# A change to a kernel

A Trainium2 kernel in raw Bass. Each change is traced through the code before it is run; then its result is given, and at the end why.

## The kernel

This version passes the check below. Parts that the changes do not touch are left out, as marked.

~~~python
import concourse.bass as bass
from concourse import mybir
from contextlib import ExitStack
def binary_conv_then_gated_ssm_block(
    nc: bass.Bass,
    x_d: bass.AP,
    conv_k_d: bass.AP,
    w1_d: bass.AP,
    w2_d: bass.AP,
    lsa_d: bass.AP,
    A_d: bass.AP,
    d_w_d: bass.AP,
# ... lines 13 to 20 left out
):
    fp32 = mybir.dt.float32
    bf16 = mybir.dt.bfloat16
    fp16 = mybir.dt.float16
    ALU = mybir.AluOpType
    ACT = mybir.ActivationFunctionType
    AX = mybir.AxisListType.X
    P = 128
    NB, H, W, C = x_d.shape
    HW = H * W
    NJ = C // P
    GS = C // 32
    RS = 16
    NS = H // RS
    SP = RS * W
    NT = SP // P
    TG = NT // 2
    TP = TG * P
    RT = TP // W
    HB = RT // 2 * W
# ... lines 41 to 43 left out
    PACK = 64.0
    HALF = (PACK + 1) / 2
    ROUND = 1.5 * 2 ** 23 * PACK
# ... lines 47 to 49 left out
    GI = min(P // NST, NB)
    NGRP = NB // GI
    NPQ = HW // P
    TC = SP
    NQB = -(-NT // 4)
    EPS = 1e-5
    assert HB * 2 == TP and NT % 2 == 0 and NB % GI == 0
    x1_d = nc.dram_tensor("x1_scratch", (NB, NJ, P, HW), fp32, kind="Internal").ap()
    feat_d = nc.dram_tensor("feat_scratch", (2, NB, HW), fp32, kind="Internal").ap()
    ssm_d = nc.dram_tensor("ssm_scratch", (2, NB, HW), fp32, kind="Internal").ap()
    y_d = nc.dram_tensor("y_scratch", (NB, HW), fp32, kind="Internal").ap()
    gate_d = nc.dram_tensor("gate_scratch", (3, NB, HW), bf16, kind="Internal").ap()
    ctx = ExitStack()
    with ctx:
        def sb(name, shape, dt=fp32):
            return ctx.enter_context(nc.sbuf_tensor(name, shape, dt))
        def pb(name, shape, dt=fp32):
            return ctx.enter_context(nc.psum_tensor(name, shape, dt))
        def sem(name):
            return ctx.enter_context(nc.semaphore(name))
        xt = sb("xt", [P, NJ, HW])
        xin = [sb(f"xin{b}", [P, NT, C]) for b in range(2)]
        xc = [sb(f"xc{b}", [P, NJ, SP]) for b in range(2)]
        signs_raw = sb("signs", [P, NJ * HP * WP], bf16)
        signs = signs_raw[:, :].rearrange("p (j h w) -> p j h w", j=NJ, h=HP)
# ... lines 75 to 81 stand in the diff
        kraw = sb("kraw", [P, NJ, 9])
# ... lines 83 to 88 stand in the diff
        xsum_p = sb("xsum_p", [P, NJ, 2 * NS])
        x1max_p = sb("x1max_p", [P, NJ, 2 * NS])
        x1sq_p = sb("x1sq_p", [P, NJ, NS])
        xsum = sb("xsum", [P, NJ])
        mean0 = sb("mean0", [P, NJ])
        nmean0 = sb("nmean0", [P, NJ])
        st = sb("st", [P, 16, NJ])
        fc_in = sb("fc_in", [P, NJ, 2])
        hid2 = sb("hid2", [NRED, 2])
        hid = sb("hid", [NRED, 1])
# ... lines 99 to 105 stand in the diff
        psum = pb("psum", [P, 8 * 512])
        bank = [psum[:, b * 1024:(b + 1) * 1024] for b in range(4)]
        turn = bank[0:2]
        max_ps = [bank[2][:, 0:512], bank[2][:, 512:1024]]
        sum_ps = [bank[3][:, 0:512], bank[3][:, 512:1024]]
        small = bank[3][:, 512:1024]
        grp_ps = turn[1][:, 1008:1008 + NJ]
# ... lines 113 to 118 stand in the diff
            return t[:, j, s * SP:(s + 1) * SP]
        NU = H2 // RT
        assert NU == NS
        def unit_part(j, u, part):
            p0 = part * H2 * W + u * TP
            return xt[:, j, p0:p0 + TP]
        def unit(j, u):
            return xt[:, j, :].rearrange("p (a n) -> p a n", a=2)[:, :, u * TP:(u + 1) * TP]
        scratch = xc[0][:, :, :].rearrange("p j n -> p (j n)").bitcast(fp16)
        packed, low_p, conv_up, conv_low = (
# ... lines 129 to 139 left out
        def hold(eng, done, value):
            eng.wait_ge(done, value)
            eng.sem_inc(holds, 1)
# ... lines 143 to 150 left out
        consts_made = sem("consts_made")
# ... lines 152 to 158 left out
        sign_steps = sem("sign_steps")
        signs_made = sem("signs_made")
        unpack_in = sem("unpack_in")
        unpack_steps = sem("unpack_steps")
# ... lines 163 to 169 stand in the diff
        st_steps = sem("st_steps")
        var_made = sem("var_made")
        ln_made = sem("ln_made")
        rstd_made = sem("rstd_made")
        fc_in_made = sem("fc_in_made")
        hid_made = sem("hid_made")
        hid_in = sem("hid_in")
        gate_made = sem("gate_made")
        gexp_in = sem("gexp_in")
# ... lines 179 to 192 stand in the diff
                             x_strips[i, s * SP:(s + 1) * SP, :].rearrange("(p t) c -> p t c", t=NT)
                             ).then_inc(strip_in[s % 2], 16)
            @block.sync
            def _(sp):
# ... lines 197 to 211 left out
                def image(i, more):
                    if more:
                        sp.wait_ge(turned, i * NTILE + NTILE)
                        load(sp, i + 1, 0)
                        load(sp, i + 1, 1)
                    for u in range(NU):
                        sp.wait_ge(added, i * NTILE + 4 * (u + 1))
                        for part in range(2):
# ... lines 220 to 239 stand in the diff
                steps(nc.gpsimd.memset(ident[:, :], 0.0))
                steps(nc.gpsimd.affine_select(out=ident[:, :], in_=ident[:, :], compare_op=ALU.not_equal, fill=1.0,
                                              base=0, pattern=[[-1, P]], channel_multiplier=1))
                steps(nc.gpsimd.memset(groups[:, :], 1.0))
                view = groups[:, :].rearrange("p (g c) -> p g c", c=GS)
                steps(nc.gpsimd.affine_select(out=view, in_=view, compare_op=ALU.is_ge, fill=0.0,
                                              base=0, pattern=[[-GS, P // GS], [0, GS]], channel_multiplier=1))
                steps(nc.gpsimd.affine_select(out=view, in_=view, compare_op=ALU.is_ge, fill=0.0,
# ... lines 248 to 276 stand in the diff
                        act.wait_ge(turned, i * NTILE + k + 1)
                        dst = strip(xt, j, s).rearrange("c (p t) -> c p t", t=NT)[:, :, g * TG:(g + 1) * TG]
                        src = turn[k % 2][:, 0:TP].rearrange("c (t p) -> c p t", t=TG)
                        nc.scalar.activation(dst, src, ACT.Identity,
                                             accum_out=xsum_p[:, j, 2 * s + g:2 * s + g + 1]).then_inc(evacuated, 1)
# ... lines 282 to 287 stand in the diff
                    def square(u):
                        act.wait_ge(added, i * NTILE + 4 * (u + 1))
                        for j in range(NJ):
                            if u or j:
                                act.wait_ge(squared, i * NU * NJ + u * NJ + j)
                            nc.scalar.activation(squares.rearrange("p (a n) -> p a n", a=2), unit(j, u),
                                                 ACT.Square, bias=nmean0[:, j:j + 1],
                                                 accum_out=x1sq_p[:, j, u:u + 1]).then_inc(squared, 1)
                    for u in range(NU):
                        for j in range(NJ):
                            k = 2 * u + j
                            act.wait_ge(convolved, i * (NU * NJ) + k + 1)
                            if k >= 2:
                                act.wait_ge(added, i * NTILE + 2 * k - 2)
                            nc.scalar.activation(packed[k % 2].rearrange("p (b n) -> p b n", b=2),
                                                 banks(turn[k % 2], HB), ACT.Identity, bias=border[:, j:j + 1],
                                                 accum_out=packsum_p[:, j, u:u + 1]).then_inc(unpack_in, 1)
                        if u:
                            square(u - 1)
                    square(NU - 1)
                    act.wait_ge(var_made, i + 1)
                    nc.scalar.activation(st[:, 6, :], st[:, 5, :], ACT.Ln).then_inc(ln_made, 1)
                    act.wait_ge(ln_made, i + 1)
                    nc.scalar.activation(st[:, 7, :], st[:, 6, :], ACT.Exp, scale=-0.5).then_inc(rstd_made, 1)
                    act.wait_ge(gexp_in, i + 1)
# ... lines 313 to 338 stand in the diff
                steps(nc.vector.tensor_reduce(border[:, :], kval[:, :, :], AX, ALU.add))
                steps(nc.vector.tensor_scalar(border[:, :], border[:, :], -HALF, None, ALU.mult))
                for j in range(NJ):
                    for t in range(9):
                        steps(nc.vector.tensor_scalar(taps[:, j, t, :], ident[:, :], kval[:, j, t:t + 1], None, ALU.mult))
                def sums_of_x(i):
                    dve.wait_ge(evacuated, i * NTILE + NTILE)
                    nc.vector.tensor_reduce(xsum[:, :], xsum_p[:, :, :], AX, ALU.add).then_inc(xsum_made, 1)
# ... lines 347 to 351 left out
                def compare(dst, rows_of, j, op1, v):
                    r0, r1 = rows_of
                    return nc.vector.tensor_scalar(dst, xt[:, j, r0 * W:r1 * W].rearrange("p (h w) -> p h w", w=W),
                                                   mean0[:, j:j + 1], v, ALU.is_ge, op1)
                def make_signs(i, u):
                    base = i * SIGN_STEPS + 2 * NJ + (NJ * u if u else -2 * NJ)
                    if u == 0:
                        for j in range(NJ):
                            compare(signs[:, j, 0:1, 1:1 + W], (H2 - 1, H2), j, ALU.mult, PACK).then_inc(sign_steps, 1)
                        for j in range(NJ):
                            dve.wait_ge(sign_steps, base + j + 1)
                            row = signs[:, j, 0:1, 1:1 + W]
                            nc.vector.tensor_scalar(row, row, 0.5, None, ALU.add)
                            compare(signs[:, j, HP - 1:HP, 1:1 + W], (H2, H2 + 1), j, ALU.add, PACK / 2
# ... lines 366 to 369 left out
                    for j in range(NJ):
                        compare(rows[j], (H2 + r0, H2 + r0 + RT), j, ALU.mult, PACK).then_inc(sign_steps, 1)
                    for j in range(NJ):
                        dve.wait_ge(sign_steps, base + j + 1)
                        last = nc.vector.scalar_tensor_tensor(
                            rows[j], xt[:, j, r0 * W:(r0 + RT) * W].rearrange("p (h w) -> p h w", w=W),
                            mean0[:, j:j + 1], rows[j], ALU.is_ge, ALU.add)
                    last.then_inc(signs_made, 1)
                def add_convolution(i, u, j):
                    k = 2 * u + j
# ... lines 380 to 393 stand in the diff
                        nc.vector.tensor_tensor_reduce(
                            out=px, in0=conv, in1=px, scale=1.0, scalar=-3.0e38, op0=ALU.add, op1=ALU.max,
                            accum_out=x1max_p[:, j, 2 * u + part:2 * u + part + 1]).then_inc(added, 1)
                def statistics(i):
                    steps = Steps(dve, st_steps, i * ST_STEPS)
                    m1, e2, d, var, rs, t = (st[:, k, :] for k in (2, 3, 4, 5, 7, 8))
                    dve.wait_ge(added, i * NTILE + NTILE)
                    steps(nc.vector.tensor_reduce(st[:, 9, :], x1max_p[:, :, :], AX, ALU.max))
                    dve.wait_ge(squared, i * (NS * NJ) + NS * NJ)
# ... lines 403 to 410 stand in the diff
                    steps(nc.vector.tensor_scalar(m1, st_ps[:, 0:NJ], 1.0 / (GS * HW), None, ALU.mult))
                    steps(nc.vector.tensor_scalar(e2, st_ps[:, NJ:2 * NJ], 1.0 / (GS * HW), None, ALU.mult))
                    steps(nc.vector.tensor_tensor(d, m1, mean0[:, :], ALU.subtract))
                    steps(nc.vector.tensor_tensor(d, d, d, ALU.mult))
                    steps(nc.vector.tensor_tensor(var, e2, d, ALU.subtract))
                    steps(nc.vector.tensor_scalar(var, var, 0.0, EPS, ALU.max, ALU.add))
                    dve.sem_inc(var_made, 1)
# ... lines 418 to 420 left out
                    steps(nc.vector.tensor_scalar(t, t, -0.5, 1.5, ALU.mult, ALU.add))
                    steps(nc.vector.tensor_tensor(rs, rs, t, ALU.mult))
                    steps(nc.vector.scalar_tensor_tensor(t, st[:, 0, :], 1.0 / HW, m1, ALU.mult, ALU.subtract))
                    steps(nc.vector.tensor_tensor(fc_in[:, :, 0], t, rs, ALU.mult))
                    steps(nc.vector.tensor_tensor(st[:, 10, :], st[:, 9, :], m1, ALU.subtract))
                    steps(nc.vector.tensor_tensor(fc_in[:, :, 1], st[:, 10, :], rs, ALU.mult))
                    dve.sem_inc(fc_in_made, 1)
                    dve.wait_ge(hid_made, i + 1)
                    steps(nc.vector.tensor_scalar(hid2[:, :], hid_ps, 0.0, None, ALU.max))
                    steps(nc.vector.tensor_tensor(hid[:, :], hid2[:, 0:1], hid2[:, 1:2], ALU.add))
                    dve.sem_inc(hid_in, 1)
                    dve.wait_ge(gate_made, i + 1)
                    steps(nc.vector.tensor_scalar(st[:, 11, :], gate_ps, -1.0, 80.0, ALU.mult, ALU.min))
                    dve.sem_inc(gexp_in, 1)
                    dve.wait_ge(gexp_made, i + 1)
                    steps(nc.vector.tensor_scalar(st[:, 13, :], st[:, 12, :], 1.0, None, ALU.add))
                    steps(nc.vector.reciprocal(st[:, 14, :], st[:, 13, :]))
                    steps(nc.vector.tensor_tensor(cur[:, 1, :], rs, st[:, 14, :], ALU.mult))
# ... lines 439 to 444 stand in the diff
                        last = nc.vector.tensor_scalar(xc[s % 2][:, j, :], strip(xt, j, s), cur[:, 0, j:j + 1],
                                                       cur[:, 1, j:j + 1], ALU.add, ALU.mult)
                    last.then_inc(gated, 1)
                def max_halves(i, s):
                    dve.wait_ge(gated, i * NS + s + 1)
                    nc.vector.tensor_tensor(xm[:, :], xc[s % 2][:, 0, :], xc[s % 2][:, 1, :], ALU.max).then_inc(maxed, 1)
                def reduce_blocks(i, s):
                    for q in range(NQB):
                        n = s * NQB + q
                        t0, t1 = 4 * q, min(4 * q + 4, NT)
                        dve.wait_ge(max_turned, i * (NQB * NS) + n + 1)
                        nc.vector.tensor_reduce(pmax[:, s, t0:t1],
                                                max_ps[n % 2][:, 0:(t1 - t0) * P].rearrange("p (t c) -> p t c", c=P),
                                                AX, ALU.max).then_inc(reduced, 1)
                sums_of_x(0)
                mean_of_x(0)
                def image(i, more):
                    make_signs(i, 0)
                    make_signs(i, 1)
                    for u in range(NU):
                        if u + 2 < NU:
                            make_signs(i, u + 2)
                        for j in range(NJ):
                            add_convolution(i, u, j)
                    statistics(i)
# ... lines 470 to 476 stand in the diff
                        reduce_blocks(i, s)
# ... lines 478 to 484 stand in the diff
                dve.sem_inc(feats_out, 1)
                with dve.Fori(0, NB - 1) as i:
                    image(i, True)
# ... lines 488 to 494 stand in the diff
                    for j in range(NJ):
                        for g in range(2):
                            k = 4 * s + 2 * j + g
                            if k >= 2:
                                pe.wait_ge(evacuated, i * NTILE + k - 1)
                            for t in range(TG):
                                last = nc.tensor.transpose(turn[k % 2][:, t * P:(t + 1) * P],
                                                           xin[b][:, g * TG + t, j * P:(j + 1) * P], ident[:, :])
                            last.then_inc(turned, 1)
                def group_sums(i):
                    pe.wait_ge(xsum_made, i + 1)
                    nc.tensor.matmul(grp_ps, groups[:, :], xsum[:, :], start=True, stop=True).then_inc(grp_made, 1)
                for s in range(NS):
                    turn_strip(0, s)
                group_sums(0)
                pe.wait_ge(taps_made, 4 + 9 * NJ)
                def image(i, more):
                    for u in range(NU):
                        pe.wait_ge(signs_made, i * NU + min(u + 2, NU))
                        for j in range(NJ):
                            k = 2 * u + j
                            if k >= 2:
                                pe.wait_ge(unpack_in, i * (NU * NJ) + k - 1)
                            for t in range(9):
                                dh, dw = divmod(t, 3)
                                for b in range(2):
                                    r = u * RT + b * (RT // 2) + dh
                                    moving = signs[:, j, r:r + RT // 2, dw:dw + W]
                                    last = nc.tensor.matmul(turn[k % 2][:, b * 512:b * 512 + HB], taps[:, j, t, :],
                                                            moving, start=t == 0, stop=t == 8)
                            last.then_inc(convolved, 1)
                    pe.wait_ge(sums_made, i + 1)
                    nc.tensor.matmul(st_ps, groups[:, :], st[:, 0:2, :].rearrange("p a j -> p (a j)"),
                                     start=True, stop=True).then_inc(st_made, 1)
                    pe.wait_ge(fc_in_made, i + 1)
                    for j in range(NJ):
                        last = nc.tensor.matmul(hid_ps, w1[:, j, :], fc_in[:, j, :], start=j == 0, stop=j == NJ - 1)
                    last.then_inc(hid_made, 1)
                    pe.wait_ge(hid_in, i + 1)
                    for j in range(NJ):
                        last = nc.tensor.matmul(gate_ps[:, j:j + 1], w2[:, j * P:(j + 1) * P], hid[:, :],
                                                start=True, stop=True)
                    last.then_inc(gate_made, 1)
                    def blocks_back(src, t0, t1, out):
                        for t in range(t0, t1):
# ... lines 540 to 566 stand in the diff
        flat = xt[:, :, :].rearrange("p j n -> p (j n)")
        def piece(k, n=SP, parts=P):
            return flat[0:parts, k * SP:k * SP + n]
        NQ = NB * NPQ
        assert NQ <= SP and NB * W <= SP
# ... lines 572 to 574 left out
        cm = [xm, hsum]
# ... lines 576 to 580 left out
        fpad = [xc[k][0:H, :, :].rearrange("p j n -> p (j n)")[:, 0:NB * WQ].rearrange("p (b w) -> p b w", w=WQ)
                for k in range(2)]
        s_out, y_in = (signs_raw[0:H, 2 * k * SP:2 * (k + 1) * SP].bitcast(fp32)[:, 0:NB * W] for k in range(2))
        assert NB * WQ <= NJ * SP
        split = xin[1][0:H, :, :].rearrange("p t c -> p (t c)").bitcast(bf16)[:, 0:3 * NB * W].rearrange(
# ... lines 586 to 613 left out
        IB = max(1, 512 // W)
        NSB = -(-NB // IB)
        with nc.Block() as block:
# ... lines 617 to 620 left out
            def evac_y(act, n):
# ... lines 622 to 624 left out
                nc.scalar.activation(yrow[n % 2].rearrange("p (b n) -> p b n", b=4),
                                     y_ps, ACT.Identity).then_inc(y_evac, 1)
            @block.sync
            def _(sp):
                sp.dma_start(pix[0].rearrange("p (b q) -> p b q", b=NB),
                             feat_d[0, :, :].rearrange("b (p q) -> p b q", p=P)).then_inc(feat_in, 16)
                sp.wait_ge(pads_made, 2)
                for k in range(2):
                    sp.dma_start(fpad[k][:, :, PAD:PAD + W],
                                 feat_d[k, :, :].rearrange("b (h w) -> h b w", w=W)).then_inc(conv_in, 16)
                sp.wait_ge(delta_go, 1)
                for k, t in ((0, pix[4]), (1, pix[1])):
                    sp.dma_start(ssm_d[k, :, :].rearrange("b (p q) -> p b q", p=P),
                                 t.rearrange("p (b q) -> p b q", b=NB)).then_inc(delta_out, 16)
                sp.wait_ge(delta_out, 32)
                for g in range(NGRP):
                    for c in range(NCH):
# ... lines 642 to 645 left out
                        for k, src in ((0, feat_d[0]), (1, ssm_d[0]), (2, ssm_d[1])):
# ... lines 647 to 662 left out
            def _(pool):
# ... lines 664 to 673 left out
                for n in range(NGRP * NCH):
# ... lines 675 to 678 left out
                    R = GI * NST
                    nc.gpsimd.tensor_scalar(bm[b][0:R], scan_in[b][0][0:R], scol[0:R, 1:2], scol[0:R, 2:3],
                                            ALU.mult, ALU.add).then_inc(bm_made, 1)
                    nc.gpsimd.tensor_scalar(cm[b][0:R], scan_in[b][0][0:R], scol[0:R, 3:4], scol[0:R, 4:5],
                                            ALU.mult, ALU.add).then_inc(cm_made, 1)
            @block.scalar
            def _(act):
                act.wait_ge(delta_steps, 3)
                nc.scalar.activation(pix[3], pix[2], ACT.Exp, scale=-1.0).then_inc(delta_act, 1)
                act.wait_ge(delta_steps, 4)
                nc.scalar.activation(pix[2], pix[4], ACT.Ln).then_inc(delta_act, 1)
                R = GI * NST
                act.wait_ge(p2_params, 16 * (5 * GI + 2))
                for n in range(NGRP * NCH):
# ... lines 693 to 696 left out
                    nc.scalar.activation(decay[b][0:R], scan_in[b][1][0:R], ACT.Exp,
                                         scale=scol[0:R, 0:1]).then_inc(decay_made, 1)
# ... lines 699 to 702 left out
                for b in range(NSB):
                    k = min(IB, NB - b * IB)
# ... lines 705 to 711 left out
            def _(dve):
# ... lines 713 to 719 left out
                steps(nc.vector.tensor_scalar(z, pix[0], dcol[:, 0:1], dcol[:, 1:2], ALU.mult, ALU.add))
# ... lines 721 to 723 left out
                steps(nc.vector.tensor_scalar(u, e, 1.0, None, ALU.add))
                dve.wait_ge(delta_act, 2)
                steps(nc.vector.tensor_scalar(u, u, -1.0, 2.0 ** -24, ALU.add, ALU.max))
# ... lines 727 to 729 left out
                steps(nc.vector.scalar_tensor_tensor(u, z, 0.0, u, ALU.max, ALU.add))
                steps(nc.vector.tensor_tensor(z, u, pix[0], ALU.mult))
                dve.sem_inc(delta_go, 1)
                dve.wait_ge(lsa_in, 16)
                dve.wait_ge(p2_consts, 5)
                for dh in range(KS):
                    for m in range(2 * KS):
# ... lines 737 to 741 left out
                        else:
                            dve.wait_ge(band_steps, n - 2 * KS + 1)
                            ins = nc.vector.scalar_tensor_tensor(
                                bands[:, dw, k, :], shifts[:, dh:dh + H], lsa[:, at:at + 1], bands[:, dw, k, :],
                                ALU.mult, ALU.add)
                        ins.then_inc(band_steps, 1)
                R = GI * NST
                steps = Steps(dve, scan_steps, 0)
                for n in range(NGRP * NCH):
# ... lines 751 to 758 left out
                    steps(nc.vector.tensor_tensor_scan(h, decay[b][0:R], dx,
                                                       0.0 if n % NCH == 0 else carry[0:R, :], ALU.mult, ALU.add))
# ... lines 761 to 765 left out
                steps(nc.vector.tensor_tensor(s_out, s_out, y_in, ALU.add))
# ... lines 767 to 772 left out
            def _(pe):
                def convolve(b):
                    k = min(IB, NB - b * IB)
                    out = s_bank[b // 2][0:H, (b % 2) * 512:(b % 2) * 512 + k * W]
                    for dw in range(KS):
                        for f in range(2):
                            last = nc.tensor.matmul(out, bands[:, dw, f, :], fpad[f][:, b * IB:b * IB + k, dw:dw + W],
                                                    start=dw == 0 and f == 0, stop=dw == KS - 1 and f == 1)
                    last.then_inc(s_made, 1)
                pe.wait_ge(band_steps, KS * 2 * KS)
                pe.wait_ge(conv_in, 16 * 2)
                R = GI * NST
                for n in range(NGRP * NCH):
# ... lines 786 to 788 left out
                    for q in range(4):
                        last = nc.tensor.matmul(y_ps[:, q, :], states[0:R, :],
                                                hs[n % 2][0:R, q * (TC // 4):(q + 1) * (TC // 4)],
                                                start=True, stop=True)
                    last.then_inc(y_made, 1)
# ... lines 794 to 796 left out
        NIT = NB // 2
        assert NB % 2 == 0
        slots = [flat[:, s * NJ * SP:(s + 1) * NJ * SP].rearrange("p (j n) -> p j n", j=NJ) for s in range(NS)]
        gate_rows = signs_raw[0:3, 0:NS * SP]
        BW = SP // 4
        def load_slot(sp, arrived, i, s):
            sp.dma_start(slots[s], x1_d[i, :, :, s * SP:(s + 1) * SP].rearrange("j c n -> c j n")
                         ).then_inc(arrived[s], 16)
            sp.dma_start(gate_rows[:, s * SP:(s + 1) * SP], gate_d[:, i, s * SP:(s + 1) * SP]
                         ).then_inc(arrived[s], 16)
        def broadcast_gate(dst, s):
            for b in range(4):
                last = nc.tensor.matmul(dst[:, b, :], ones3[:, :],
                                        gate_rows[:, s * SP + b * BW:s * SP + (b + 1) * BW], start=True, stop=True)
            return last
# ... lines 812 to 816 left out
        wsum = sb("wsum", [P, NB, 2 * NJ])
# ... lines 818 to 830 left out
        with nc.Block() as block:
            @block.sync
            def _(sp):
                for s in range(NS):
                    load_slot(sp, arrived3, 0, s)
                def step(it, more):
                    for n in range(NN):
                        if n < NS or more:
                            sp.wait_ge(u_made3, it * (2 * NN) + 2 * (n + 1) + U3)
                            load_slot(sp, arrived3, it * 2 + n // NS + 1, n % NS)
                if NIT > 1:
                    with sp.Fori(0, NIT - 1) as it:
# ... lines 843 to 845 left out
            def _(pe):
                with pe.Fori(0, NIT) as it:
# ... lines 848 to 852 left out
            def _(act):
                act.sem_inc(squared3, Q3)
                with act.Fori(0, NIT) as it:
                    for n in range(NN):
                        for j in range(NJ):
                            act.wait_ge(u_made3, it * (2 * NN) + 2 * n + j + 1 + U3)
                            u = xc[n % 2][:, j, :]
                            nc.scalar.activation(u, u, ACT.Square,
                                                 accum_out=g2_p[:, j, n % NS:n % NS + 1]).then_inc(squared3, 1)
# ... lines 862 to 864 left out
                nc.scalar.activation(bn[:, 5, :], bn[:, 4, :], ACT.Exp, scale=-0.5).then_inc(bn_exp, 1)
            @block.vector
            def _(dve):
                dve.sem_inc(u_made3, U3)
                with dve.Fori(0, NIT) as it:
                    for n in range(NN):
# ... lines 871 to 876 left out
                        for j in range(NJ):
                            dve.wait_ge(squared3, it * (2 * NN) + 2 * (n - 2) + j + 1 + Q3)
                            nc.vector.scalar_tensor_tensor(
                                fours(xc[n % 2][:, j, :]), fours(slots[s][:, j, :]), curs[:, h, j:j + 1],
                                gate_ps3[n % 2], ALU.add, ALU.mult,
                                accum_out=g1_p[:, j, s:s + 1]).then_inc(u_made3, 1)
                        if s == NS - 1:
                            dve.wait_ge(squared3, it * (2 * NN) + 2 * (n + 1) + Q3)
                            dve.wait_ge(u_made3, it * (2 * NN) + 2 * (n + 1) + U3)
                            for k, t in ((0, g1_p), (1, g2_p)):
                                nc.vector.tensor_reduce(bnsum[:, bass.ds(it * 2 + h, 1), k * NJ:(k + 1) * NJ],
                                                        t[:, :, :].rearrange("p (o j) s -> p o j s", o=1),
                                                        AX, ALU.add).then_inc(reduced3, 1)
                steps = Steps(dve, bn_steps, 0)
                dve.wait_ge(reduced3, 2 * NB)
                count = 1.0 / (NB * HW)
# ... lines 893 to 896 left out
                steps(nc.vector.tensor_reduce(bn[:, 0:2, :].rearrange("p a j -> p (a j)"),
                                              wsum[:, :, :].rearrange("p b k -> p k b"), AX, ALU.add))
# ... lines 899 to 902 left out
                steps(nc.vector.tensor_scalar(var, var, 0.0, EPS, ALU.max, ALU.add))
                dve.sem_inc(bn_var, 1)
# ... lines 905 to 907 left out
                steps(nc.vector.tensor_scalar(t, t, -0.5, 1.5, ALU.mult, ALU.add))
                steps(nc.vector.tensor_tensor(rs, rs, t, ALU.mult))
                scale, shift = bn[:, 6, :], bn[:, 7, :]
                steps(nc.vector.tensor_tensor(scale, rs, gammas[:, :], ALU.mult))
                steps(nc.vector.tensor_tensor(t, mean, scale, ALU.mult))
                steps(nc.vector.tensor_tensor(shift, betas[:, :], t, ALU.subtract))
                for j in range(NJ):
                    steps(nc.vector.tensor_scalar(par[:, :, NJ + j], par[:, :, NJ + j], scale[:, j:j + 1],
# ... lines 916 to 928 left out
        with nc.Block() as block:
            @block.sync
            def _(sp):
                for s in range(NS):
                    load_slot(sp, arrived4, 0, s)
                def step(it, more):
                    for n in range(NN):
                        i, s = it * 2 + n // NS, n % NS
                        sp.wait_ge(staged, it * (NN * TG) + (n + 1) * TG + E4)
                        sp.dma_start(out_strips[i, s * SP:(s + 1) * SP, :].rearrange("(p t) c -> p t c", t=NT),
                                     xin[n % 2][:, :, :]).then_inc(written[n % 2], 16)
                        if n < NS or more:
                            load_slot(sp, arrived4, i + 1, s)
                if NIT > 1:
                    with sp.Fori(0, NIT - 1) as it:
# ... lines 944 to 948 left out
            def _(pe):
# ... lines 950 to 956 left out
                def step(it, more):
                    for n in range(NN):
                        if n + 2 < NN or more:
                            spread(it, n + 2)
                        pe.wait_ge(x2_made, it * (2 * NN) + 2 * (n + 1) + X4)
                        for k in range(TG):
                            if k != 3:
                                pe.wait_ge(staged, it * (NN * TG) + n * TG + (k if k > 3 else k + 1))
                            for v in range(2):
                                for j in range(NJ):
                                    block_in = slots[n % NS][:, j, :].rearrange("c (p t) -> c t p", t=NT)[:, 2 * k + v, :]
                                    last = nc.tensor.transpose(
                                        out_ps[k % 4][:, v * C + j * P:v * C + (j + 1) * P], block_in, ident[:, :])
                            last.then_inc(turned4, 1)
                if NIT > 1:
                    with pe.Fori(0, NIT - 1) as it:
# ... lines 973 to 975 left out
            def _(act):
                act.sem_inc(staged, E4)
                for b in range(2):
                    act.sem_inc(written[b], W4)
                def relu(it, n):
                    h = n // NS % 2
                    for j in range(NJ):
                        act.wait_ge(u_made4, it * (2 * NN) + 2 * n + j + 1)
                        u = xc[n % 2][:, j, :]
                        nc.scalar.activation(u, u, ACT.Relu, bias=bn[:, 7, j:j + 1],
                                             scale=curs[:, h, NJ + j:NJ + j + 1]).then_inc(relu_made, 1)
                relu(0, 0)
                def step(it, more):
                    for n in range(NN):
                        if n + 1 < NN or more:
                            relu(it, n + 1)
                        act.wait_ge(written[n % 2], it * (16 * NS) + 16 * (n // 2) + W4)
                        for k in range(TG):
                            act.wait_ge(turned4, it * (NN * TG) + n * TG + k + 1)
                            nc.scalar.activation(xin[n % 2][:, 2 * k:2 * k + 2, :].rearrange("p t c -> p (t c)"),
                                                 out_ps[k % 4], ACT.Identity).then_inc(staged, 1)
                if NIT > 1:
                    with act.Fori(0, NIT - 1) as it:
# ... lines 999 to 1001 left out
            def _(dve):
                def make_u(it, n, first=False):
# ... lines 1004 to 1011 left out
                    for j in range(NJ):
                        nc.vector.scalar_tensor_tensor(
                            fours(xc[n % 2][:, j, :]), fours(slots[s][:, j, :]), curs[:, h, j:j + 1],
                            gate_ps4, ALU.add, ALU.mult).then_inc(u_made4, 1)
                dve.sem_inc(x2_made, X4)
                make_u(0, 0, True)
                def step(it, more):
                    for n in range(NN):
                        if n + 1 < NN or more:
                            make_u(it, n + 1)
                        for j in range(NJ):
                            dve.wait_ge(relu_made, it * (2 * NN) + 2 * n + j + 1)
                            u = xc[n % 2][:, j, :]
                            x1 = slots[n % NS][:, j, :]
                            nc.vector.tensor_tensor(x1, u, x1, ALU.add).then_inc(x2_made, 1)
                if NIT > 1:
                    with dve.Fori(0, NIT - 1) as it:
                        step(it, True)
                step(NIT - 1, False)
def kernel(**inputs):
# ... lines 1032 to 1035 left out
    C = a["x"].shape[3]
    halves = lambda v: v.reshape(C // 128, 128, -1).transpose(1, 0, 2)
    arrays = {
        "x": a["x"],
        "conv_k": halves(a["L0_conv_kernel"].reshape(9, C).T),
# ... lines 1041 to 1061 left out
~~~

## The check

Each version is built for the chip and then run in the instruction-level simulator with its race detector on. The run must end, and the outputs must be finite and agree with the reference within bounds. A version can fail by a data race, a semaphore race, a deadlock, NaN or inf, wrong values, a read of memory that it has not written, or a refusal by the build. The simulator fills memory that was never written with NaN and refuses most reads of bytes that still belong to an earlier tile. The race detector takes semaphore waits and drains, with what follows from them, as order. Queue order serves between TensorE's matmuls and transposes, except in the row-tile case below; on another engine it does not order a compute instruction's write after an earlier compute instruction's read, whatever the distance. It also counts as data races, when nothing orders them, two engines on one PSUM bank and 32-partition quadrant, reads included; two matmuls from different row tiles of one tiling mode into one bank and quadrant; and two Pool instructions in which different Q7 cores both read or both write the same 16 partitions, the cores being counted from each operand's start partition. A wait on an engine's compute instruction covers its earlier compute instructions. Most reads of SBUF or PSUM bytes last written under another tensor's name are refused, padding included.

## Change 1, to the kernel above

~~~diff
--- before.py
+++ after.py
@@ -75,7 +75,8 @@
         border = sb("border", [P, NJ])
         hsum = sb("hsum", [P, SP])
         squares = hsum[:, 0:SP // 2].bitcast(bf16)
-        lowacc = hsum[:, SP // 2:SP].bitcast(fp16).rearrange("p (j n) -> p j n", j=NJ)
+        SQ = SP // 4
+        srow = [hsum[:, SP // 2 + b * SQ:SP // 2 + (b + 1) * SQ] for b in range(2)]
         xm = sb("xm", [P, SP])
         packsum_p = sb("packsum_p", [P, NJ, NS])
         taps = sb("taps", [P, NJ, 9, P], bf16)
@@ -83,6 +84,11 @@
         kval = sb("kval", [P, NJ, 9])
         ident = sb("ident", [P, P])
         groups = sb("groups", [P, P])
+        ones = sb("ones", [P, P])
+        sv = sb("sv", [P, NJ, 32])
+        sprod = sb("sprod", [P, NJ])
+        soff = sb("soff", [P, 1])
+        lowsum_p = sb("lowsum_p", [P, NJ, NS])
         ones3 = sb("ones3", [3, P], bf16)
         w1 = sb("w1", [P, NJ, NRED])
         w2 = sb("w2", [NRED, C])
@@ -99,7 +105,6 @@
         cur = sb("cur", [P, 2, NJ])
         par = sb("par", [P, NB, 2 * NJ])
         bnsum = sb("bnsum", [P, NB, 2 * NJ])
-        pmean = sb("pmean", [P, NS, NT])
         pmax = sb("pmax", [P, NS, NT])
         gammas = sb("gammas", [P, NJ])
         betas = sb("betas", [P, NJ])
@@ -113,6 +118,7 @@
         st_ps = small[:, 136:136 + 2 * NJ]
         hid_ps = small[0:NRED, 144:146]
         gate_ps = small[:, 152:152 + NJ]
+        soff_ps = small[:, 160:161]
         x_strips = x_d.rearrange("b h w c -> b (h w) c")
         out_strips = out_d.rearrange("b h w c -> b (h w) c")
         def strip(t, j, s):
@@ -163,7 +169,6 @@
         convolved = sem("convolved")
         added = sem("added")
         squared = sem("squared")
-        summed = sem("summed")
         stored = sem("stored")
         sums_made = sem("sums_made")
         st_made = sem("st_made")
@@ -179,14 +184,17 @@
         gexp_made = sem("gexp_made")
         gated = sem("gated")
         maxed = sem("maxed")
-        halves_summed = sem("halves_summed")
+        sv_made = sem("sv_made")
+        soff_out = sem("soff_out")
+        soff_made = sem("soff_made")
+        sum_out = [sem(f"sum_out{b}") for b in range(2)]
         max_turned = sem("max_turned")
         reduced = sem("reduced")
-        sum_turned = sem("sum_turned")
+        summed = sem("summed")
         averaged = sem("averaged")
         feats_out = sem("feats_out")
         SIGN_STEPS = 2 * NJ + NJ * NU
-        ST_STEPS = 28
+        ST_STEPS = 31
         with nc.Block() as block:
             def load(sp, i, s):
                 sp.dma_start(xin[s % 2][:, :, :],
@@ -220,20 +228,24 @@
                             p0 = part * H2 * W + u * TP
                             sp.dma_start(x1_d[i, :, :, p0:p0 + TP].rearrange("j c n -> c j n"),
                                          xt[:, :, p0:p0 + TP]).then_inc(stored, 16)
-                    if more:
-                        for s in range(2, NS):
+                    for s in range(NS):
+                        if more and s >= 2:
                             sp.wait_ge(turned, i * NTILE + NTILE + 4 * (s - 1))
                             load(sp, i + 1, s)
+                        sp.wait_ge(averaged, i * NS + s + 1)
+                        sp.dma_start(feat_d[0, i, s * SP:(s + 1) * SP].rearrange("(q n) -> q n", q=4),
+                                     srow[s % 2][0:P:32, :]
+                                     ).then_inc(sum_out[s % 2], 16)
                     sp.wait_ge(reduced, i * (NQB * NS) + NQB * NS)
-                    sp.wait_ge(averaged, i * (NQB * NS) + NQB * NS)
-                    for k, t in ((0, pmean), (1, pmax)):
-                        sp.dma_start(feat_d[k, i, :].rearrange("(s p t) -> p s t", s=NS, p=P),
-                                     t[:, :, :]).then_inc(feats_out, 16)
+                    sp.dma_start(feat_d[1, i, :].rearrange("(s p t) -> p s t", s=NS, p=P),
+                                 pmax[:, :, :]).then_inc(feats_out, 16)
                 with sp.Fori(0, NB - 1) as i:
                     image(i, True)
                 image(NB - 1, False)
                 sp.wait_ge(stored, 32 * NU * NB)
-                sp.wait_ge(feats_out, 32 * NB + 1)
+                sp.wait_ge(feats_out, 16 * NB + 1)
+                for b in range(2):
+                    sp.wait_ge(sum_out[b], NB * 16 * ((NS + 1 - b) // 2) + 1)
             @block.gpsimd
             def _(pool):
                 steps = Steps(pool, consts_made, 0)
@@ -248,29 +260,11 @@
                                               base=GS - 1, pattern=[[GS, P // GS], [0, GS]], channel_multiplier=-1))
                 steps(nc.gpsimd.memset(ones3[:, :], 1.0))
                 steps(nc.gpsimd.memset(signs_raw[:, :], HALF))
-                def image(i):
-                    for u in range(NU):
-                        for j in range(NJ):
-                            k = 2 * u + j
-                            if u == 0:
-                                hold(pool, unpack_steps, i * (3 * NU * NJ) + 3 * k + 3)
-                                nc.gpsimd.tensor_copy(lowacc[:, j, :], conv_low[k % 2]).then_inc(summed, 1)
-                            else:
-                                pool.wait_ge(unpack_steps, i * (3 * NU * NJ) + 3 * k + 3)
-                                pool.wait_ge(summed, i * (NU * NJ) + k - 1)
-                                nc.gpsimd.tensor_tensor(lowacc[:, j, :], lowacc[:, j, :], conv_low[k % 2],
-                                                        ALU.add).then_inc(summed, 1)
-                    for s in range(NS):
-                        pool.wait_ge(gated, i * NS + s + 1)
-                        if s:
-                            pool.wait_ge(sum_turned, i * (NQB * NS) + s * NQB)
-                        nc.gpsimd.tensor_tensor(hsum[:, :], xc[s % 2][:, 0, :], xc[s % 2][:, 1, :],
-                                                ALU.add).then_inc(halves_summed, 1)
-                with pool.Fori(0, NB) as i:
-                    image(i)
+                steps(nc.gpsimd.memset(ones[:, :], 1.0))
             def evacuate(act, i, s, reuse):
                 if reuse:
                     act.wait_ge(gated, (i - 1) * NS + s + 1)
+                    act.wait_ge(summed, (i - 1) * NS + s + 1)
                 for j in range(NJ):
                     for g in range(2):
                         k = 4 * s + 2 * j + g
@@ -282,6 +276,8 @@
             @block.scalar
             def _(act):
                 nc.scalar.preload_act_table_set("natural_log_exp_and_others")
+                for b in range(2):
+                    act.sem_inc(sum_out[b], 1)
                 for s in range(NS):
                     evacuate(act, 0, s, False)
                 def image(i, more):
@@ -313,26 +309,24 @@
                     nc.scalar.activation(st[:, 12, :], st[:, 11, :], ACT.Exp).then_inc(gexp_made, 1)
                     if more:
                         act.wait_ge(stored, i * (32 * NU) + 32 * NU)
-                    act.wait_ge(feats_out, i * 32 + 1)
-                    if more:
-                        evacuate(act, i + 1, 0, True)
+                    act.wait_ge(soff_out, i + 1)
+                    nc.scalar.activation(soff[:, :], soff_ps, ACT.Identity).then_inc(soff_made, 1)
+                    act.wait_ge(soff_made, i + 1)
                     for s in range(NS):
-                        if more and s + 1 < NS:
-                            evacuate(act, i + 1, s + 1, True)
-                        for q in range(NQB):
-                            act.wait_ge(sum_turned, i * (NQB * NS) + s * NQB + q + 1)
-                            for t in range(4 * q, min(4 * q + 4, NT)):
-                                block_sum = sum_ps[(s * NQB + q) % 2][:, (t % 4) * P:(t % 4 + 1) * P]
-                                last = nc.scalar.activation(block_sum, block_sum, ACT.Identity, scale=1.0 / C,
-                                                            accum_out=pmean[:, s, t:t + 1])
-                            last.then_inc(averaged, 1)
+                        act.wait_ge(summed, i * NS + s + 1)
+                        b, per = s % 2, 16 * ((NS + 1 - s % 2) // 2)
+                        act.wait_ge(sum_out[b], i * per + 16 * (s // 2) + 1)
+                        nc.scalar.activation(srow[b], sum_ps[b][:, 0:SQ], ACT.Identity, bias=soff[:, 0:1]
+                                             ).then_inc(averaged, 1)
+                        if more:
+                            evacuate(act, i + 1, s, True)
                 with act.Fori(0, NB - 1) as i:
                     image(i, True)
                 image(NB - 1, False)
             @block.vector
             def _(dve):
                 dve.wait_ge(params_in, 80)
-                dve.wait_ge(consts_made, 7)
+                dve.wait_ge(consts_made, 8)
                 steps = Steps(dve, taps_made, 0)
                 steps(nc.vector.tensor_scalar(kval[:, :, :], kraw[:, :, :], 0.0, 4.0, ALU.is_ge, ALU.mult))
                 steps(nc.vector.tensor_scalar(kval[:, :, :], kval[:, :, :], -2.0, None, ALU.add))
@@ -380,14 +374,12 @@
                     b = k % 2
                     base = i * (3 * NU * NJ) + 3 * k
                     dve.wait_ge(unpack_in, i * (NU * NJ) + k + 1)
-                    if k >= 2:
-                        dve.wait_ge(summed, i * (NU * NJ) + k - 1)
                     nc.vector.tensor_scalar(low_p[b], packed[b], ROUND, ROUND, ALU.add, ALU.subtract
                                             ).then_inc(unpack_steps, 1)
                     dve.wait_ge(unpack_steps, base + 1)
                     nc.vector.tensor_tensor(conv_up[b], packed[b], low_p[b], ALU.subtract).then_inc(unpack_steps, 1)
-                    nc.vector.tensor_scalar(conv_low[b], low_p[b], 1.0 / PACK, None, ALU.mult
-                                            ).then_inc(unpack_steps, 1)
+                    nc.vector.tensor_scalar(conv_low[b], low_p[b], 1.0 / PACK, 0.0, ALU.mult, ALU.add,
+                                            accum_out=lowsum_p[:, j, u:u + 1]).then_inc(unpack_steps, 1)
                     for part, conv in enumerate((conv_up[b], conv_low[b])):
                         hold(dve, unpack_steps, base + 2 + part)
                         px = unit_part(j, u, part)
@@ -403,8 +395,8 @@
                     steps(nc.vector.tensor_reduce(st[:, 1, :], x1sq_p[:, :, :], AX, ALU.add))
                     steps(nc.vector.tensor_reduce(t, packsum_p[:, :, :], AX, ALU.add))
                     steps(nc.vector.tensor_tensor(t, t, xsum[:, :], ALU.add))
-                    dve.wait_ge(summed, i * (NU * NJ) + NU * NJ)
-                    steps(nc.vector.tensor_reduce(st[:, 15, :], lowacc[:, :, :], AX, ALU.add))
+                    dve.wait_ge(unpack_steps, i * (3 * NU * NJ) + 3 * NU * NJ)
+                    steps(nc.vector.tensor_reduce(st[:, 15, :], lowsum_p[:, :, :], AX, ALU.add))
                     steps(nc.vector.scalar_tensor_tensor(st[:, 0, :], st[:, 15, :], 1.0 - PACK, t, ALU.mult, ALU.add))
                     dve.sem_inc(sums_made, 1)
                     dve.wait_ge(st_made, i + 1)
@@ -439,6 +431,12 @@
                     steps(nc.vector.tensor_scalar(cur[:, 0, :], m1, -1.0, None, ALU.mult))
                     steps(nc.vector.tensor_copy(par[:, bass.ds(i, 1), :],
                                                 cur[:, :, :].rearrange("p (o a) j -> p o (a j)", o=1)))
+                    steps(nc.vector.scalar_tensor_tensor(sprod[:, :], cur[:, 0, :], 1.0 / C, cur[:, 1, :],
+                                                         ALU.mult, ALU.mult))
+                    for j in range(NJ):
+                        steps(nc.vector.tensor_scalar(sv[:, j, :], ones[:, 0:32], cur[:, 1, j:j + 1], 1.0 / C,
+                                                      ALU.mult, ALU.mult))
+                    dve.sem_inc(sv_made, 1)
                     assert steps.n == ST_STEPS, steps.n
                 def make_gated(s):
                     for j in range(NJ):
@@ -470,7 +468,7 @@
                     make_gated(0)
                     max_halves(i, 0)
                     make_gated(1)
-                    dve.wait_ge(feats_out, i * 32 + 1)
+                    dve.wait_ge(feats_out, i * 16 + 1)
                     for s in range(NS):
                         if more and s == NS - 1:
                             sums_of_x(i + 1)
@@ -478,7 +476,7 @@
                         if s + 1 < NS:
                             max_halves(i, s + 1)
                         if s + 2 < NS:
-                            dve.wait_ge(halves_summed, i * NS + s + 1)
+                            dve.wait_ge(maxed, i * NS + s + 1)
                             make_gated(s + 2)
                     if more:
                         mean_of_x(i + 1)
@@ -488,7 +486,7 @@
                 image(NB - 1, False)
             @block.tensor
             def _(pe):
-                pe.wait_ge(consts_made, 7)
+                pe.wait_ge(consts_made, 8)
                 def turn_strip(i, s):
                     b, per = s % 2, 16 * ((NS + 1 - s % 2) // 2)
                     pe.wait_ge(strip_in[b], i * per + 16 * (s // 2 + 1))
@@ -540,27 +538,33 @@
                             last = nc.tensor.transpose(out[:, (t - t0) * P:(t - t0 + 1) * P],
                                                        src.rearrange("c (p t) -> c t p", t=NT)[:, t, :], ident[:, :])
                         return last
-                    if more:
-                        turn_strip(i + 1, 0)
+                    def channel_sums(s):
+                        for j in range(NJ):
+                            for q in range(4):
+                                n0 = s * SP + q * SQ
+                                last = nc.tensor.matmul(sum_ps[s % 2][32 * q:32 * (q + 1), 0:SQ], sv[:, j, :],
+                                                        xt[:, j, n0:n0 + SQ], start=j == 0, stop=j == NJ - 1)
+                        last.then_inc(summed, 1)
+                    pe.wait_ge(sv_made, i + 1)
+                    for j in range(NJ):
+                        last = nc.tensor.matmul(soff_ps, ones[:, :], sprod[:, j:j + 1], start=j == 0, stop=j == NJ - 1)
+                    last.then_inc(soff_out, 1)
                     for s in range(NS):
+                        if s == 1:
+                            pe.wait_ge(soff_made, i + 1)
+                        if s >= 2:
+                            pe.wait_ge(averaged, i * NS + s - 1)
+                        channel_sums(s)
+                        if more:
+                            turn_strip(i + 1, s)
                         pe.wait_ge(maxed, i * NS + s + 1)
                         for q in range(NQB):
                             n = s * NQB + q
                             if n >= 2:
                                 pe.wait_ge(reduced, i * (NQB * NS) + n - 1)
                             blocks_back(xm[:, :], 4 * q, min(4 * q + 4, NT), max_ps[n % 2]).then_inc(max_turned, 1)
-                        if more:
-                            if s + 1 < NS:
-                                turn_strip(i + 1, s + 1)
-                            else:
-                                group_sums(i + 1)
-                        pe.wait_ge(halves_summed, i * NS + s + 1)
-                        for q in range(NQB):
-                            n = s * NQB + q
-                            if n >= 2:
-                                pe.wait_ge(averaged, i * (NQB * NS) + n - 1)
-                            blocks_back(hsum[:, :], 4 * q, min(4 * q + 4, NT), sum_ps[n % 2]
-                                        ).then_inc(sum_turned, 1)
+                    if more:
+                        group_sums(i + 1)
                 with pe.Fori(0, NB - 1) as i:
                     image(i, True)
                 image(NB - 1, False)
~~~

### Trace

1. Hunks in order.
 - `lowacc` goes; `srow` is two slices of the upper half of `hsum`.
 - New SBUF: `ones`, `sv`, `sprod`, `soff`, `lowsum_p`; `pmean` goes. New PSUM view `soff_ps` = `small[:, 160:161]`.
 - Semaphores: `halves_summed` and `sum_turned` go; `sv_made`, `soff_out`, `soff_made`, `sum_out[2]` come; `summed` is now raised by TensorE. `ST_STEPS` becomes 31.
 - Sync: mean rows leave strip by strip from `srow`; `feats_out` counts 16 per image.
 - Pool: its image loop is dropped, a `ones` memset added; `consts_made` goes to 8.
 - Scalar: `evacuate` also waits `summed`; bias evacuation into `srow`.
 - Vector: `conv_low` gains `accum_out`; `sv` and `sprod` are made; `make_gated(s + 2)` waits `maxed`.
 - TensorE: `channel_sums`, the `soff_ps` matmul, reordered `turn_strip`.

2. Shapes. W is not printed; C=256 gives NJ=2. For trips, W=H=64 is assumed: SP=1024, NT=8, TG=4, TP=512, NS=NU=4, NQB=2, SQ=256, NTILE=16. At these sizes `squares` is hsum columns 0..511; `srow` is 512..767 and 768..1023. These are disjoint.

3. Arithmetic. `make_gated` forms (x+cur0)*cur1. The mean over channels is sum(x*cur1/C) + sum(cur0*cur1/C). `sv` holds cur1/C in 32 columns and `sprod` holds cur0*cur1/C; the `ones` matmul totals `sprod` over partitions and over j. Quadrant q therefore holds pixels s*SP+q*SQ onward, and `srow[s % 2][0:P:32, :]` picks partitions 0, 32, 64, 96, matching "(q n) -> q n". `evacuate` stores at column p*NT+t, the natural pixel order, so the layout agrees.

4. Low sums. `conv_low` is low_p/64, accumulated in fp32; an add in op1 with 0.0 yields a plain sum. All four u columns of `lowsum_p` are written before `dve.wait_ge(unpack_steps, i * (3 * NU * NJ) + 3 * NU * NJ)`, which is 24 for i=0. The reduce gives [P, NJ], as before.

5. Was the removed `summed` wait also protecting Vector's own reuse of `conv_low[b]`? At k=2, `unpack_in` >= 3 comes from a ScalarE instruction that waited `added` >= 2, which is both parts of k=0. At k=7 that wait is 12, the end of k=5. The old reads are finished.

6. `xc` reuse without Pool: `make_gated(2)` overwrites xc[0] after `maxed` >= 1, the end of the only remaining reader. In the next image ScalarE's `packed` write waits `convolved`, behind TensorE's wait on `maxed` for s=3. The first `make_gated(0)` follows the `added` wait in `statistics`.

7. Bank 6 and bank 7. `sum_ps[1]` and `small` share bank 7, and `soff_ps` at column 160 lies inside the SQ columns of `channel_sums(1)`. Can that matmul destroy `soff_ps` before ScalarE reads it? `pe.wait_ge(soff_made, i + 1)` at s=1 excludes it. Vector's `gate_ps` read precedes `sv_made`, assuming `Steps` (class left out) waits as its other uses need. For s=2 the wait is `averaged` 1 and for s=3 it is 2: the same-bank predecessors. In the next image TensorE waits `unpack_in`, a later ScalarE instruction than the last `averaged`, before touching banks 6 or 7.

8. Accumulation. For each j the four q write different quadrants. On trn2, the Trainium skill's page on PSUM says a first matmul clears the written bits over the bank and only the quadrants it writes. So j=0 at q=1 leaves q=0 intact, and j=1 adds everywhere.

9. Operand legality. Outputs are [32,SQ] fp32, within one bank, starting at 0, 32, 64, 96. The skill's TensorE page allows these starts as column tiles. Rows are full K=128, so no two row tiles meet. How the builder derives the position for an fp32 matmul at 96 is not printed; this is residual risk.

10. `srow` counts. ScalarE raises each `sum_out` once. `per` is 32 for both b. At i=0: s=0 waits 1, s=2 waits 17; at i=1, s=0 waits 33. Each b has one DMA in flight, because the next needs `averaged`, which needed the previous full 16. The last image reaches 32*NB+1, the value of the final Sync wait.

11. `xt` overwritten for image i+1: `evacuate` waits `gated` and `summed` for that strip, and `stored` before the loop. TensorE's reads of `xt` are covered by `summed`, and the x1 writes by `sv_made`.

12. `soff` is rewritten next image after ScalarE's own s=3 read. `soff_out` comes from TensorE, which waited `unpack_in` issued after that read; a wait on an engine's compute instruction covers its earlier compute instructions. The read after write has `act.wait_ge(soff_made, i + 1)`. `sv` and `sprod` are rewritten after Vector's `st_made` wait, later than TensorE's reads.

13. Deadlock, middle image. TensorE: sums 0, strip 0, blocks 0. ScalarE: averaged 1, evacuate 0. Sync: averaged 1, averaged 2, turned strip 0, load 2. Load 2 needs `averaged` 2, but TensorE reaches sums 1 before strip 2, and strip 1 was loaded at the image start. Load 3 needs `averaged` 3, from sums 2, issued before `turn_strip(i+1, 2)`. Vector at s=3 blocks in `sums_of_x` for the evacuation of strip 3; that needs gated 4 (made in trip s=1), sums 3 and strip 3, all ahead of TensorE's `maxed` wait. For sums 3, TensorE needs the s=2 blocks, whose `reduced` values come from Vector's reduces of earlier blocks. `group_sums` follows, and `mean_of_x` comes after Vector's last reduce. No cycle appears.

14. Turn banks: `turn_strip(i+1, 0)` has no wait at k=0,1, yet `sv_made` follows Vector's waits on every `unpack_in`, so the convolution tiles have been read.

15. Other counts. Pool constants: seven earlier plus `ones` is 8. Statistics adds 1+NJ=3, giving 31. `feats_out`: Vector waits 16i+1, the final wait is 16*NB+1; pmax moves once per image. `holds` loses Pool increments; no printed line waits on it. Growth is under 1 KiB per partition.

16. Weighing. No fault is found. The riskiest new access is `channel_sums(1)` over `soff_ps` in bank 7, closed by the `soff_made` wait. Remaining doubt is the builder's view of column tiles at partition 96 and left-out lines. A pass is forecast.

Verdict before the run: it passes the check (chance of passing: 77 in 100).

### Result

The version passed the check. It also gave the right result on a Trainium2 chip.

## Why change 1 passed

A near version deadlocked:

~~~text
DeadlockException: Deadlock detected!
simulate(): machine quiescent with 20 timeline(s) still parked — deadlock:
  Core 0: PE waits for ACT, ACT waits for PE.
  The program has branches, so an instruction said to be still to come may never run.
  Core 0: PE is stuck at I-2631 (Matmult, kernel.py:500): evacuated (Sem109) is 28 and must be >= 29. ACT I-650 (Activation, kernel.py:275) would add 1, but comes 4 instructions after I-8135, where ACT is stuck; 27 more instructions would add to it.
  Core 0: ACT 
~~~

From that version to this one:

~~~diff
--- before.py
+++ after.py
@@ -229,9 +229,8 @@
                             sp.dma_start(x1_d[i, :, :, p0:p0 + TP].rearrange("j c n -> c j n"),
                                          xt[:, :, p0:p0 + TP]).then_inc(stored, 16)
-                    if more:
-                        for s in range(2, NS):
+                    for s in range(NS):
+                        if more and s >= 2:
                             sp.wait_ge(turned, i * NTILE + NTILE + 4 * (s - 1))
                             load(sp, i + 1, s)
-                    for s in range(NS):
                         sp.wait_ge(averaged, i * NS + s + 1)
                         sp.dma_start(feat_d[0, i, s * SP:(s + 1) * SP].rearrange("(q n) -> q n", q=4),
@@ -551,6 +550,4 @@
                         last = nc.tensor.matmul(soff_ps, ones[:, :], sprod[:, j:j + 1], start=j == 0, stop=j == NJ - 1)
                     last.then_inc(soff_out, 1)
-                    if more:
-                        turn_strip(i + 1, 0)
                     for s in range(NS):
                         if s == 1:
@@ -559,4 +556,6 @@
                             pe.wait_ge(averaged, i * NS + s - 1)
                         channel_sums(s)
+                        if more:
+                            turn_strip(i + 1, s)
                         pe.wait_ge(maxed, i * NS + s + 1)
                         for q in range(NQB):
@@ -565,9 +564,6 @@
                                 pe.wait_ge(reduced, i * (NQB * NS) + n - 1)
                             blocks_back(xm[:, :], 4 * q, min(4 * q + 4, NT), max_ps[n % 2]).then_inc(max_turned, 1)
-                        if more:
-                            if s + 1 < NS:
-                                turn_strip(i + 1, s + 1)
-                            else:
-                                group_sums(i + 1)
+                    if more:
+                        group_sums(i + 1)
                 with pe.Fori(0, NB - 1) as i:
                     image(i, True)
~~~

The easiest break was a cycle between TensorE and ScalarE. `evacuate` now holds `act.wait_ge(summed, (i - 1) * NS + s + 1)`, and ScalarE's row evacuation waits on `summed` before it. `turn_strip` needs those evacuations through `pe.wait_ge(evacuated, i * NTILE + k - 1)` from k=2. Here `channel_sums(s)` stands just before `turn_strip(i + 1, s)`, so `summed` depends on no transpose of the same strip.

The near version issued `turn_strip(i + 1, 0)` before any `channel_sums`. Its tile k=2 needs NTILE + 1. The message shows TensorE at 28 needing 29, so NTILE is 28 and NS is 7: all of image 0 evacuated, nothing of image 1. ScalarE's side is cut off; it is likely stuck on `summed` >= 1, raised only behind the parked transpose. The rule comes from the code: TensorE's queue cannot reach the increment while an earlier wait is unmet.

The Sync order matters too. The old separate loops would send no `srow` until strip 4 was turned (the load of strip 6 waits for it), while ScalarE needs the first `sum_out` DMA at s=2. That second cycle was not run on its own; the merged loop sends `srow` for strips 0 and 1 before any such wait.

The trace in hindsight. The forecast was right. Step 13 decided it: sums 0 precede strip 0, sums 2 precede `turn_strip(i+1, 2)`, and Sync sends rows between loads.

Step 2 is false: "NS=NU=4" and "NTILE=16". The message's 28 and 29 give 7 and 28; W is not printed. Step 4 is false in "All four u columns" and "24": with NU=7 there are seven columns and the wait is 42 for i=0. Step 10 is false: "`per` is 32 for both b"; it is 64 and 48, so s=0 of image 1 waits 65, not "33", and the final waits are 64*NB+1 and 48*NB+1, not "32*NB+1". Step 13 is false in "Vector at s=3 blocks in `sums_of_x`": that is s=6, needing gated 7 from trip s=4. Steps 6 and 12 likewise name s=3 where the last strip is s=6.

Steps 2, 7 and 15 touched left-out lines. The pass settles the column-tile doubt of step 9.

To carry over. When an evacuation gains a wait on another engine's new result, check that this engine's queue issues the result before any instruction that waits for that evacuation, and that the Sync queue does not put a load wait ahead of the store that frees the buffer where that load wait depends on the store.
